# A change to a kernel

A Trainium2 kernel in raw Bass. Each change is traced through the code before it is run; then its result is given, and at the end why.

## The inputs

From the reference program:

~~~python
kernel_name = 'mk_gnn_ffn_d4_gnn_r8_33c211'
~~~

The reference program's inputs, by name, type and shape:

~~~text
x: float32 [256, 768]
src: int32 [4352]
dst: int32 [4352]
edge_type_3: int32 [4352]
L0_gnn_query_embs: float32 [8, 64, 768]
L0_gnn_W_rel1: float32 [3, 768, 768]
L0_gnn_W_root1: float32 [768, 768]
L0_gnn_b1: float32 [768]
L0_gnn_W_rel2: float32 [3, 768, 768]
L0_gnn_W_root2: float32 [768, 768]
L0_gnn_b2: float32 [768]
L0_gnn_Wg: float32 [768, 1536]
L0_gnn_bg: float32 [768]
L0_gnn_Wq: float32 [768, 1536]
L0_gnn_bq: float32 [768]
L0_ffn_router_w: float32 [768, 8]
L0_ffn_w_gate: float32 [8, 768, 768]
L0_ffn_w_up: float32 [8, 768, 768]
L0_ffn_w_down: float32 [8, 768, 768]
L0_ffn_ws_gate: float32 [768, 384]
L0_ffn_ws_up: float32 [768, 384]
L0_ffn_ws_down: float32 [384, 768]
L0_ffn_sg_w: float32 [768, 1]
L0_ffn_sg_b: float32 [1]
L1_gnn_W_fc: float32 [64, 64]
L1_gnn_attn_l: float32 [12, 64]
L1_gnn_attn_r: float32 [12, 64]
L1_gnn_W_res: float32 [64, 64]
L1_ffn_ln1_w: float32 [768]
L1_ffn_ln2_w: float32 [768]
L1_ffn_c_attn_w: float32 [2304, 768]
L1_ffn_c_proj_w: float32 [768, 768]
L1_ffn_w_g: float32 [8, 768]
L1_ffn_c_fc: float32 [8, 768, 3072]
L1_ffn_c_proj_e: float32 [8, 3072, 768]
L2_gnn_W1: float32 [3, 768, 768]
L2_gnn_q1: float32 [768, 4]
L2_gnn_k1: float32 [768, 4]
L2_gnn_b1: float32 [768]
L2_gnn_W2: float32 [3, 768, 768]
L2_gnn_q2: float32 [768, 1]
L2_gnn_k2: float32 [768, 1]
L2_gnn_b2: float32 [768]
L2_ffn_switch_w: float32 [768, 8]
L2_ffn_switch_b: float32 [8]
L2_ffn_w1: float32 [8, 768, 384]
L2_ffn_b1: float32 [8, 384]
L2_ffn_w2: float32 [8, 384, 768]
L2_ffn_b2: float32 [8, 768]
L3_gnn_W: float32 [768, 768]
L3_gnn_b: float32 [768]
L3_ffn_norm1_w: float32 [768]
L3_ffn_Wq: float32 [768, 768]
L3_ffn_Wk: float32 [768, 768]
L3_ffn_Wv: float32 [768, 768]
L3_ffn_Wo: float32 [768, 768]
L3_ffn_norm2_w: float32 [768]
L3_ffn_gate_w: float32 [8, 768]
L3_ffn_Weg: float32 [8, 384, 768]
L3_ffn_Weu: float32 [8, 384, 768]
L3_ffn_Wed: float32 [8, 768, 384]
L3_ffn_Wsg: float32 [768, 768]
L3_ffn_Wsu: float32 [768, 768]
L3_ffn_Wsd: float32 [768, 768]
~~~

## The kernel

This version passes the check below. Parts that the changes do not touch are left out, as marked.

~~~python
import math
from contextlib import ExitStack
import numpy as np
import concourse.bass as bass
from concourse import mybir
F32 = mybir.dt.float32
BF16 = mybir.dt.bfloat16
I32 = mybir.dt.int32
ALU = mybir.AluOpType
ACT = mybir.ActivationFunctionType
AX = mybir.AxisListType
P = 128
T = 256
TC = T // P
D = 768
DC = D // P
HALF = D // 2
NREL = 3
NEDGE = 4352
EC = NEDGE // P
HEADS, HD = 12, 64
RH = 4
QB, QL, QN = 8, 64, T // 8
NEXP = 8
SLOT = 64
WIDE = 128
THIRD = 32
NARROW = 3 * THIRD
# ... lines 29 to 31 left out
NSLOT = 5
# ... lines 33 to 35 left out
        self.make, self.sems, self.now, self.value, self.slot = make, {}, {}, {}, {}
# ... lines 37 to 41 left out
    def mark(self, name, key=0, by=1):
        n = self.now.get(name, 0) + by
        self.now[name] = n
        if not self.counted:
            self.value[name, key] = n
        return self.sem(name), by
    def at(self, name, key=0):
        if self.counted:
            return self.sem(name), self.value[name, key]
        return self.sem(name), 1
# ... lines 52 to 64 left out
class Lane:
    def __init__(self, e, name, counts, ident=None):
        self.e, self.counts, self.met, self.ident = e, counts, {}, ident
# ... lines 68 to 70 left out
    def wait_ge(self, sem, value):
        if self.met.get(sem.name, 0) < value:
            self.e.wait_ge(sem, value)
            self.met[sem.name] = value
# ... lines 75 to 78 left out
    def then(self, ins):
        ins.then_inc(*self.step())
        self.wait_ge(*self.pending)
    def mm(self, out, lhsT, rhs, start, stop):
        return self.e.matmul(out, lhsT, rhs, start=start, stop=stop)
    def tr(self, out, src, n=P):
        return self.e.transpose(out, src, self.ident[0:n, 0:n])
    def tt(self, out, a, b, op):
        return self.e.tensor_tensor(out, a, b, op)
    def ts(self, out, a, s1, op0, s2=None, op1=None):
        if op1 is None:
            return self.e.tensor_scalar(out, a, s1, None, op0)
        return self.e.tensor_scalar(out, a, s1, s2, op0, op1)
# ... lines 92 to 96 left out
    def red(self, out, a, op):
        return self.e.tensor_reduce(out, a, AX.X, op)
    def cp(self, out, a):
        return self.e.tensor_copy(out, a)
    def rec(self, out, a):
        return self.e.reciprocal(out, a)
    def act(self, out, a, f, bias=None, scale=1.0, accum=None):
        kw = {"scale": scale}
        if bias is not None:
            kw["bias"] = bias
        if accum is not None:
            kw["accum_out"] = accum
        return self.e.activation(out, a, f, **kw)
    def copy(self, out, a):
        return self.e.copy(out, a)
    def dma(self, dst, src):
        return self.e.dma_start(dst, src)
def bc(ap, shape):
    return ap.broadcast_to(shape)
def as_tok(buf):
    return buf.rearrange("p c (h n) -> p (c h) n", h=2)
def w3(ap, k, n):
    return ap[:, 0:k * n].rearrange("p (k n) -> p k n", k=k)
def build(nc, dram, out_dram):
    ctx = ExitStack()
    with ctx:
        counts = Counts(lambda name: ctx.enter_context(nc.semaphore(name)))
        mark, at = counts.mark, counts.at
        def sb(name, shape, dt=F32, where=ctx):
            return where.enter_context(nc.sbuf_tensor(name, shape, dt))
        PS = ctx.enter_context(nc.psum_tensor("banks", [P, 8, 512], F32))
        ring = sb("weight_ring", [P, NSLOT, WCOLS])
        x_tok = sb("x_tok", [P, TC, D])
        xn_tok = sb("xn_tok", [P, TC, D])
        xT = sb("xT", [P, DC, T])
        A_ds = sb("A_ds", [P, TC, NREL, T])
        ident = sb("ident", [P, P])
# ... lines 134 to 136 left out
        iota_slot = sb("iota_slot", [P, WIDE])
        before = sb("before", [P, TC, T])
        stat = sb("stat", [P, 64])
# ... lines 140 to 145 left out
        def load(q, key, *parts):
            n = len(q.units)
            slot = n % NSLOT
# ... lines 149 to 157 left out
        def unit(key, start=0, n=None):
            return ring[:, counts.slot.get(key, 0), start:WCOLS if n is None else start + n]
        def loaded(key):
            return at(f"slot{counts.slot.get(key, 0)}_loaded", key)
        def project_T_pe(pe, key, mv, first=True, stop=True):
# ... lines 163 to 169 left out
        def project_tok_pe(pe, key, st, first=True):
# ... lines 171 to 178 left out
        def norm_dve(v, key, dst, src, eps, eps_first=None, center=True, ready=None):
# ... lines 180 to 210 left out
        def idle_products_pe(pe, n, bank=7):
# ... lines 212 to 222 left out
        def tok_to_T_dve(v, key, weight=None):
# ... lines 224 to 231 left out
        def tok_to_T_act(a, key, weight=None):
# ... lines 233 to 305 left out
        def small_logits_pe(pe, key, src_T, w, n, bias=None):
# ... lines 307 to 386 left out
        hT = xT
# ... lines 388 to 430 left out
        def query_split_act(a, n):
            bank, c, col, r_ = 4 + n % 4, n // 2, slice(n % 2 * HALF, (n % 2 + 1) * HALF), rest[:, n % 2, :]
# ... lines 433 to 436 left out
        def query_split_dve(v, n):
            bank, c, col, r_ = 4 + n % 4, n // 2, slice(n % 2 * HALF, (n % 2 + 1) * HALF), rest[:, n % 2, :]
# ... lines 439 to 616 left out
        def gate_pe(pe, l):
# ... lines 618 to 643 left out
            pe.wait_ge(*loaded(("Wqh", l)))
            pe.wait_ge(*loaded(("Wqi", l)))
# ... lines 646 to 677 left out
        def gate_act(a, l):
            for c in range(TC):
                a.wait_ge(*(at("unit_free", ("Wgh", l)) if c else at("node_ps", (l, "rows"))))
# ... lines 681 to 687 left out
            for step in range(2 * QB * DC):
# ... lines 689 to 691 left out
                bank = step_bank(l, step)
                a.wait_ge(*at("summed", (l, step)))
                a.act(PS[:, bank:bank + 2, :], PS[:, bank:bank + 2, :], ACT.Sigmoid).then_inc(*mark("attended", (l, step)))
# ... lines 695 to 703 left out
        def gate_dve(v, l):
# ... lines 705 to 722 left out
            for it in range(QB * DC):
                f, b = divmod(it, QB)
                w = work[:, it % 2, :]
                for q in range(2):
                    step = 2 * it + q
                    bank = step_bank(l, step)
# ... lines 729 to 742 left out
            for g in range(DC // 2):
# ... lines 744 to 746 left out
                v.tt(hT[:, o2, :], hT[:, o2, :], gth[:, o2, :], ALU.add).then_inc(*mark("gated", (l, g)))
# ... lines 748 to 769 left out
        def L0_gnn_act(a):
# ... lines 771 to 779 left out
            a.copy(selg[:], sel_f).then_inc(*mark("sel_cast"))
# ... lines 781 to 800 left out
        def L0_gnn_pe(pe):
# ... lines 802 to 806 left out
            for c in range(TC):
                for f in range(DC):
                    if c == 0 and f % 2 == 0:
                        pe.wait_ge(*at("gated", (1, f // 2)))
# ... lines 811 to 828 stand in the diff
                    "over": sb(f"{stage}_over", [P, TC, NEXP], F32, st),
                    "over_all": sb(f"{stage}_over_all", [P, NEXP, T], F32, st),
                    "over_row": sb(f"{stage}_over_row", [16, T], F32, st),
                    "over_h": sb(f"{stage}_over_h", [P, 2, T], F32, st),
                    "piece": sb(f"{stage}_piece", [P, 3, D], F32, st),
                    "slot": sb(f"{stage}_slots", [P, TC, NEXP], F32, st),
                    "gt": sb(f"{stage}_gates", [P, TC, 16], F32, st),
                    "sc": [sb(f"{stage}_route{i}", [P, TC, NEXP], F32, st) for i in range(5)],
                    "weight": None, "hc": hc_n, "stage": stage, "gate_w": gate_w, "up_w": up_w, "down_w": down_w}
        def select_dve(v, B, e):
            s, b, slot, mask, gate, S = B["stage"], e % 2, B["slot"], B["sc"][1], B["gt"], B["S"]
# ... lines 840 to 994 stand in the diff
                    c0 = HALF if g == 3 else 0
                    t = pe.mm(PS[THIRD * g:THIRD * (g + 1), bank, 0:HALF], rows(k, min(g, 2)), w[:, k, c0:c0 + HALF],
                              k == 0, k == n - 1)
            t.then_inc(*last)
        def narrow_part_pe(pe, bank, col, shift, rows, w, n, last):
            for k in range(n):
                for g in range(4):
                    c0 = HALF + g // 2 * (HALF // 2)
                    o = col + (shift if g < 2 else 0)
# ... lines 1004 to 1019 stand in the diff
        def packed_turn_pe(pe, B, e):
            s = B["stage"]
            pe.wait_ge(*at("xd_dve", (s, e)))
            for c in range(TC):
                t = pe.tr(PS[0:NARROW, 7, c * P:(c + 1) * P], B["S"][:, e % 2, 1, c, :])
            if e == 1:
                pe.wait_ge(*at("worst", s))
                t = pe.tr(PS[0:1, 7, T:T + P], stat[:, 52:53])
            t.then_inc(*mark("routed_cb_ps", (s, e)))
        def packed_hidden_pe(pe, B, e):
            s, h = B["stage"], B["h"]
            pe.wait_ge(*at("routed_h", (s, e, 0)))
            for j in range(3):
                pe.tr(PS[:, 5, j * P:(j + 1) * P], h[:, j * P:(j + 1) * P])
            pe.wait_ge(*at("routed_h", (s, e, 1)))
            for z in range(2):
                own = slice(SLOT * z, SLOT * (z + 1))
                c0 = HALF + (0 if z else 3 * SLOT)
# ... lines 1038 to 1044 stand in the diff
            return B["hT"][:, c0:c0 + THIRD]
        def packed_combine_pe(pe, B, e):
            s, b = B["stage"], e % 2
            pe.wait_ge(*at("cbT", (s, e)))
            wait_expert_out(pe, B, e)
            for c in range(TC):
                for hf in range(2):
                    pe.mm(PS[:, 2 * c + hf, 0:HALF], B["cbT"][0:NARROW, e % 3, c * P:(c + 1) * P],
                          B["out"][0:NARROW, b, hf * HALF:(hf + 1) * HALF], False, False)
        def packed_pe(pe, B):
# ... lines 1055 to 1057 left out
            for e in range(NEXP):
                gkey, ukey, dkey = (B[n](e)[0] for n in ("gate_w", "up_w", "down_w"))
                gw, uw, dw = (w3(unit(key), DC, D) for key in (gkey, ukey, dkey))
                def xd(k, z):
                    return B["xd"][:, e % 2, k, THIRD * z:THIRD * (z + 1)]
                wait_xd(pe, B, e)
                pe.wait_ge(*loaded(gkey))
# ... lines 1065 to 1068 left out
                pe.wait_ge(*loaded(ukey))
                wide_part_pe(pe, 5, xd, uw, DC, mark("routed_up", (s, e, 0)))
                pe.wait_ge(*at("routed_silu", (s, e, 1)))
# ... lines 1072 to 1079 left out
                pe.wait_ge(*loaded(dkey))
                pe.wait_ge(*at("hidden_T_act", (s, e)))
                pe.wait_ge(*at("hidden_T_dve", (s, e)))
                if e + 1 < NEXP:
                    pe.wait_ge(*at("cbT", (s, e + 1)))
                if e == 0:
                    pe.wait_ge(*at("flag", s))
                wide_part_pe(pe, 7, lambda o, z: hidden_block(B, o, z), dw, hc, mark("routed_down", (s, e)))
                narrow_part_pe(pe, 6, 0, 0, lambda o, z: hidden_block(B, o, z), dw, hc, mark("unit_free", dkey))
            packed_combine_pe(pe, B, NEXP - 1)
        def packed_xd(lane, B, e, engine):
# ... lines 1091 to 1100 stand in the diff
                if e + 1 < NEXP:
                    select_dve(v, B, e + 1)
                if e == 0:
                    overflow_dve_worst(v, B)
                v.wait_ge(*at("routed_silu", (s, e, 0)))
                v.wait_ge(*at("routed_up", (s, e, 0)))
                v.tt(h[:, 0:HALF], PS[:, 5, 0:HALF], B["silu"][:, 0:HALF], ALU.mult).then_inc(*mark("routed_h", (s, e, 0)))
                v.wait_ge(*at("routed_silu", (s, e, 1)))
                v.wait_ge(*at("unit_free", B["up_w"](e)[0]))
                v.tt(h[:, HALF:HALF + T], PS[:, 6, T:2 * T], B["silu"][:, HALF:HALF + T],
                     ALU.mult).then_inc(*mark("routed_h", (s, e, 1)))
                if e + 1 < NEXP:
                    packed_xd(v, B, e + 1, "dve")
                v.wait_ge(*at("hidden_turned", (s, e)))
# ... lines 1115 to 1131 stand in the diff
                a.wait_ge(*at("unit_free", B["gate_w"](e)[0]))
                a.act(silu[:, HALF:HALF + T], PS[:, 6, 0:T], ACT.Silu).then_inc(*mark("routed_silu", (s, e, 1)))
                if e + 1 < NEXP:
                    packed_xd(a, B, e + 1, "act")
# ... lines 1136 to 1147 stand in the diff
            for o in range(hc):
                bank = 4 + o % 4
                if o >= 4:
                    pe.wait_ge(*at("shared_h", (key, o - 4)))
                pe.wait_ge(*loaded(gkey))
                for k in range(DC):
                    t = pe.mm(PS[:, bank, 0:T], gw[:, k, o * P:(o + 1) * P], xT[:, k, :], k == 0, k == DC - 1)
                if o == hc - 1 and gkey != ukey:
                    t.then_inc(*mark("unit_free", gkey))
                pe.wait_ge(*loaded(ukey))
# ... lines 1158 to 1161 left out
                else:
                    t.then_inc(*mark("unit_free", ukey))
            dw = w3(unit(down_u, 0, hc * D), hc, D)
            pe.wait_ge(*loaded(down_u))
# ... lines 1166 to 1172 left out
        def shared_act(a, key, hc, ukey, tmp):
            for o in range(hc):
                a.wait_ge(*(at("shared_up", (key, o)) if o < hc - 1 else at("unit_free", ukey)))
                a.act(tmp[:, o % 4, :], PS[:, 4 + o % 4, 0:T], ACT.Silu).then_inc(*mark("shared_silu", (key, o)))
        def shared_dve(v, key, hc, h, tmp, scale):
            for o in range(hc):
                v.wait_ge(*at("shared_silu", (key, o)))
                t = v.tt(h[:, o, :], PS[:, 4 + o % 4, T:2 * T], tmp[:, o % 4, :], ALU.mult)
                if scale is not None:
                    v.then(t)
                    t = v.tt(h[:, o, :], h[:, o, :], scale, ALU.mult)
# ... lines 1184 to 1190 stand in the diff
            v.then(v.tt(over[:], over[:], gate, ALU.mult))
# ... lines 1192 to 1199 stand in the diff
            lane.wait_ge(*at("flag", s))
            taken = lane.e.value_load(B["flag"][0:1, 0:1], min_val=0, max_val=1)
            with lane.e.If(taken > 0):
# ... lines 1203 to 1207 left out
        def over_sp(q, B):
            s = B["stage"]
            for e in range(NEXP):
                for o in range(B["hc"]):
# ... lines 1212 to 1215 left out
                        q.dma(B["piece"][:, i, :].rearrange("p (k n) -> p k n", k=DC),
                              src[e].rearrange("p (k n) -> p k n", k=DC)[:, :, o * P:(o + 1) * P]
                              ).then_inc(*mark(f"{s}_over_pieces", (e, o), 16))
# ... lines 1219 to 1227 stand in the diff
                t = pe.tr(PS[0:NEXP, 4, c * P:(c + 1) * P], B["over"][:, c, :])
            t.then_inc(*mark(f"{s}_over_ps", "cols"))
            pe.wait_ge(*at(f"{s}_over_sb", "row"))
# ... lines 1231 to 1253 left out
        def over_dve(v, B):
            s = B["stage"]
            v.wait_ge(*at(f"{s}_over_ps", "cols"))
            v.cp(B["over_row"][0:NEXP, :], PS[0:NEXP, 4, 0:T]).then_inc(*mark(f"{s}_over_sb", "row"))
            v.cp(as_tok(over_rows(B)), acc_tok).then_inc(*mark(f"{s}_over_sb", "acc"))
            for r in range(NEXP):
                v.wait_ge(*at(f"{s}_over_ps", ("spread", r)))
                v.cp(B["over_all"][:, r, :], PS[:, 6 + r % 2, 0:T]).then_inc(*mark(f"{s}_over_sb", ("spread_dve", r)))
# ... lines 1262 to 1271 left out
        def over_act(a, B):
            s = B["stage"]
            for eo in range(NEXP * B["hc"]):
                a.wait_ge(*at(f"{s}_over_ps", ("up", eo)))
                a.act(B["over_h"][:, 0, :], PS[:, 4, 0:T], ACT.Silu).then_inc(*mark(f"{s}_over_silu", eo))
        def over_pool(g, B):
# ... lines 1278 to 1284 stand in the diff
            shared_h0 = sb("shared_h", [P, DC // 2, T], F32, st)
            shared_t0 = sb("silu", [P, 4, T], F32, st)
        R0_PARTS = (("L0s", 0), ("L0s", DC * HALF))
        def L0_ffn_sp(q):
            for e in range(NEXP):
                load(q, ("L0g", e), dram["L0_ffn_w_gate"][e])
                load(q, ("L0u", e), dram["L0_ffn_w_up"][e])
                load(q, ("L0d", e), dram["L0_ffn_w_down"][e])
# ... lines 1293 to 1312 left out
        def L0_ffn_act(a):
# ... lines 1314 to 1322 left out
            a.act(alpha, alpha, ACT.Exp, scale=-1.0).then_inc(*mark("shared_alpha"))
# ... lines 1324 to 1329 left out
        def L0_ffn_dve(v):
# ... lines 1331 to 1352 left out
            v.tt(oh1, oh1, oh2, ALU.add).then_inc(*mark("mask", "L0_ffn"))
            v.wait_ge(*at("mask", "L0_ffn"))
# ... lines 1355 to 1383 left out
        def edge_exp_act(a, key, unit_, E, neg_max):
            a.wait_ge(*at("edge_max", (key, unit_)))
            a.act(E, E, ACT.Exp, bias=neg_max, scale=-1.0).then_inc(*mark("edge_exp", (key, unit_)))
# ... lines 1387 to 1471 left out
        def L1_gnn_act(a):
            a.wait_ge(*at("gat_vec_ps"))
            a.wait_ge(*at("gat_vec_zero"))
            for k in range(2):
                own = slice(HD * k, HD * (k + 1))
# ... lines 1477 to 1515 left out
        def L1_gnn_dve(v):
# ... lines 1517 to 1550 left out
            own = y_mid[:].rearrange("p c (g h e) -> p (c g) h e", g=2, e=HD)
# ... lines 1552 to 1607 left out
        def heads_pe(pe, key, units, qT_, kT_, v_, Pm, PT, dg, causal):
            def scores(f):
# ... lines 1610 to 1618 left out
                for c in range(TC):
                    n = keys_of(c, causal)
                    for j in range(2):
                        own = slice(HD * j, HD * (j + 1))
# ... lines 1623 to 1699 left out
        def heads_dve(v, key, units, dsts, Pm, PT, dg, causal):
            def largest(h):
# ... lines 1702 to 1705 left out
                else:
                    for c in range(TC):
                        n = keys_of(c, True)
                        t = v.e.tensor_tensor_reduce(out=Pm[:, h, c, 0:n], in0=s[:, c, 0:n], in1=causal[:, c, 0:n],
                                                     scale=-1.0, scalar=3.0e38, op0=ALU.add, op1=ALU.min,
# ... lines 1711 to 1767 left out
        def cb_copies(lane, key, cbT, engine):
            cp = lane.copy if engine == "act" else lane.cp
# ... lines 1770 to 1773 left out
        def dispatched_dve(v, key, xdT, cbT, width, weight=None):
            dispatched_copies(v, key, xdT, "dve", weight, width)
            cb_copies(v, key, cbT, "dve")
        def dispatched_act(a, key, xdT, cbT, width, weight=None):
# ... lines 1778 to 1846 left out
        def L1_ffn_pe(pe):
# ... lines 1848 to 1869 left out
            for e in range(NEXP + 1):
                for u in range(HID):
# ... lines 1872 to 1887 left out
                    if e:
# ... lines 1889 to 1894 left out
                        for k in range(DC):
                            for h in range(2):
                                at0 = k % 3 * P + k // 3 * SLOT
# ... lines 1898 to 2003 left out
        def vec_turn_pe(pe, l, r):
            n, b = 2 * RGAT_HEADS[l], vec_bank(l, r)
            pe.wait_ge(*at("gat_vec", ("rows", l, r)))
            for s in range(2):
                own = slice(HD * s, HD * s + n)
# ... lines 2009 to 2011 left out
        def vec_rows_act(a, l, r):
            n, b = 2 * RGAT_HEADS[l], vec_bank(l, r)
            a.wait_ge(*at("unit_free", ("rgat_in", l, r)))
            for s in range(2):
                own = slice(HD * s, HD * s + n)
# ... lines 2017 to 2026 left out
        def rgat_pe(pe, l, qkw, next_qkw=None):
            nh = RGAT_HEADS[l]
            key = ("L2_gnn", l)
            rows = NREL * nh
# ... lines 2031 to 2219 left out
        def rgat_dve(v, l):
            nh = RGAT_HEADS[l]
            key = ("L2_gnn", l)
            rows = NREL * nh
# ... lines 2224 to 2339 left out
        def L2_ffn_pe(pe):
# ... lines 2341 to 2368 left out
            def down(e):
                wb = w3(unit(("L2w", e), DC * HALF), 3, D)
                bank = hidden_bank_of(e // 2) if e % 2 else 4
# ... lines 2372 to 2377 left out
                for k in range(3):
                    for h in range(2):
                        at0 = k * P + e % 2 * SLOT
# ... lines 2381 to 2407 left out
        def L2_ffn_pool(g):
            norm_pool(g, "L2_ffn")
            g.wait_ge(*at("degree"))
            g.tt(dinv3, deg3, stat[:, 62:64], ALU.pow).then_inc(*mark("dinv"))
        def L2_ffn_dve(v):
# ... lines 2413 to 2422 left out
            v.ts(stat[:, 42:44], m, -1.0, ALU.mult).then_inc(*mark("logits", "L2_ffn"))
# ... lines 2424 to 2453 left out
            t.then_inc(*mark("S", "L2_ffn"))
# ... lines 2455 to 2473 left out
            for c in range(TC):
                x2 = as_tok(x_tok[:])[:, 2 * c:2 * c + 2, :]
                v.tt(x2, acc_tok[:, 2 * c:2 * c + 2, :], x2, ALU.add).then_inc(*mark("rows", ("L2_ffn_out", c)))
        with ExitStack() as st:
            agg3 = sb("gcn_aggT", [P, DC, T], F32, st)
        def gcn_matrix_dve(v):
# ... lines 2480 to 2484 left out
            v.red(deg3, A3[:], ALU.add).then_inc(*mark("degree"))
# ... lines 2486 to 2491 left out
        def L3_gnn_pe(pe):
# ... lines 2493 to 2499 left out
            pe.wait_ge(*at("rows", ("L2_ffn_out", 1)))
# ... lines 2501 to 2505 left out
            for k in range(TC):
                pe.wait_ge(*at("rows", ("L3_gnn", k)))
# ... lines 2508 to 2513 left out
            pe.wait_ge(*loaded("L3_gnn"))
# ... lines 2515 to 2522 left out
        def agg3_copy(lane, g, engine):
            lane.wait_ge(*at("agg3_ps", g))
            o, s = agg3[:, 2 * g:2 * g + 2, :].rearrange("p a t -> p (a t)"), PS[:, 4 + g, :]
            if engine == "act":
                lane.copy(o, s).then_inc(*mark("agg3_act"))
            else:
                lane.cp(o, s).then_inc(*mark("agg3_dve", g))
# ... lines 2530 to 2544 left out
        with ExitStack() as st0:
# ... lines 2546 to 2553 left out
            with ExitStack() as st:
                R3 = routed_buffers(st, "r3", DC // 2, lambda e: (("L3gu", e), 0), lambda e: (("L3gu", e), DC * HALF),
# ... lines 2556 to 2572 left out
        def L3_ffn_pe(pe):
# ... lines 2574 to 2580 left out
            pe.wait_ge(*at("rows", ("L3_ffn_y", 1)))
# ... lines 2582 to 2588 left out
            pe.wait_ge(*ready)
            small_logits_pe(pe, "L3_ffn", xT, gw, NEXP)
            pe.wait_ge(*at("kept", ("L3_ffn_y", 1)))
# ... lines 2592 to 2598 stand in the diff
            (nw, gw), ready = smalls("L3_ffn")
            a.wait_ge(*ready)
            keep_act(a, "L3_ffn", 0, x_tok, "L3_ffn_1")
# ... lines 2602 to 2604 left out
            qkv_copies(a, "L3_ffn", QKV3, (qT3, kT3), (0, 1), "act", -1.0 / math.sqrt(HD))
            heads_act(a, "L3_ffn", QKV3, (qT3, kT3, v3), xT, Pm3, PT3, False)
            keep_act(a, "L3_ffn_y", 0, y3, "L3_ffn_2")
# ... lines 2608 to 2614 stand in the diff
            a.copy(as_tok(x_tok[:])[:, 0:2, :], acc_tok[:, 0:2, :]).then_inc(*mark("kept", "out"))
        def L3_ffn_pool(g):
            norm_pool(g, "L3_ffn_1")
            inner_norm_pool(g, "L3_ffn_y")
            norm_pool(g, "L3_ffn_2")
            taken_branch(g, R3, over_pool)
        def L3_ffn_dve(v):
# ... lines 2622 to 2637 left out
            v1, v2, z = stat[:, 44:46], stat[:, 46:48], stat[:, 48:50]
            top2(v, oh1, oh2, probs, v1, v2, tm, s2)
            v.then(v.tt(z, v1, v2, ALU.add))
            v.then(v.ts(z, z, 1e-20, ALU.add))
            v.then(v.rec(z, z))
            v.tt(oh1, oh1, oh2, ALU.add).then_inc(*mark("mask", "L3_ffn"))
            v.wait_ge(*at("mask", "L3_ffn"))
# ... lines 2645 to 2651 stand in the diff
            v.cp(as_tok(x_tok[:])[:, 2:4, :], acc_tok[:, 2:4, :]).then_inc(*mark("rows", "out"))
        def sync_program(q):
            L0_gnn_sp(q)
# ... lines 2655 to 2662 left out
            q.wait_ge(*at("rows", "out"))
# ... lines 2664 to 2746 left out
def _rows(w):
# ... lines 2748 to 2815 left out
~~~

## The check

Each version is built for the chip and then run in the instruction-level simulator with its race detector on. The run must end, and the outputs must be finite and agree with the reference within bounds. A version can fail by a data race, a semaphore race, a deadlock, NaN or inf, wrong values, a read of memory that it has not written, or a refusal by the build. The simulator fills memory that was never written with NaN and refuses most reads of bytes that still belong to an earlier tile.

## Change 1, to the kernel above

~~~diff
--- before.py
+++ after.py
@@ -811,18 +811,14 @@
                     t = pe.mm(PS[:, 2 * c + f // 3, f % 3 * P:(f % 3 + 1) * P], hT[:, f, c * P:(c + 1) * P], ident[:],
                               False, f % 3 == 2)
                 t.then_inc(*mark("turned_back", ("gate", 1, c)))
-        def routed_buffers(st, stage, hc_n, gate_w, up_w, down_w, wide=WIDE):
-            if wide == NARROW:
-                own = {"h": sb(f"{stage}_h", [P, HALF + T], F32, st),
-                       "hT": sb(f"{stage}_hT", [P, 512 + SLOT], F32, st),
-                       "silu": sb(f"{stage}_silu", [P, HALF + T], F32, st),
-                       "rows": sb(f"{stage}_rows", [P, TC, D], F32, st)}
-            else:
-                own = {"h": sb(f"{stage}_h", [P, 2, DC, WIDE], F32, st),
-                       "silu": sb(f"{stage}_silu", [P, 2, WIDE], F32, st)}
-            return {**own, "wide": wide,
-                    "xd": sb(f"{stage}_xd", [P, 2, DC, wide], F32, st),
-                    "S": sb(f"{stage}_S", [P, 2, 2, TC, wide], F32, st),
+        def routed_buffers(st, stage, hc_n, gate_w, up_w, down_w):
+            inner = HALF + T if hc_n == DC else T + NARROW
+            return {"h": sb(f"{stage}_h", [P, inner], F32, st),
+                    "hT": sb(f"{stage}_hT", [P, NARROW * hc_n], F32, st),
+                    "silu": sb(f"{stage}_silu", [P, inner], F32, st),
+                    "rows": sb(f"{stage}_rows", [P, TC, D], F32, st),
+                    "xd": sb(f"{stage}_xd", [P, 2, DC, NARROW], F32, st),
+                    "S": sb(f"{stage}_S", [P, 2, 2, TC, NARROW], F32, st),
                     "cbT": sb(f"{stage}_cbT", [P, 3, T], F32, st),
                     "out": sb(f"{stage}_out", [P, 2, D], F32, st),
                     "flag": flags[stage],
@@ -840,155 +836,18 @@
             if e >= 2:
                 v.wait_ge(*at("routed_cb_ps", (s, e - 2)))
             for c in range(TC):
-                t = v.ts(S[:, b, 0, c, :], iota_slot[:, 0:B["wide"]], slot[:, c, e:e + 1], ALU.is_equal, mask[:, c, e:e + 1],
+                t = v.ts(S[:, b, 0, c, :], iota_slot[:, 0:NARROW], slot[:, c, e:e + 1], ALU.is_equal, mask[:, c, e:e + 1],
                          ALU.mult)
             v.then(t)
             for c in range(TC):
                 t = v.ts(S[:, b, 1, c, :], S[:, b, 0, c, :], gate[:, c, e:e + 1], ALU.mult)
             t.then_inc(*mark("selected", (s, e)))
-        def dispatch_pe(pe, B, e):
-            s, b = B["stage"], e % 2
-            pe.wait_ge(*at("selected", (s, e)))
-            if e >= 2:
-                wait_expert_out(pe, B, e - 2)
-            for f in range(DC):
-                for c in range(TC):
-                    t = pe.mm(PS[:, 6 + f // 3, (f % 3) * WIDE:(f % 3 + 1) * WIDE], xn_tok[:, c, f * P:(f + 1) * P],
-                              B["S"][:, b, 0, c, :], c == 0, c == TC - 1)
-                if f % 3 == 2:
-                    t.then_inc(*mark("dispatched", (s, e, f // 3)))
-        def dispatch_dve(v, B, e):
-            s, b = B["stage"], e % 2
-            v.wait_ge(*at("dispatched", (s, e, 0)))
-            o, i = B["xd"][:, b, 0:3, :], w3(PS[:, 6, :], 3, WIDE)
-            if B["weight"] is None:
-                t = v.cp(o, i)
-            else:
-                t = v.tt(o, i, bc(B["weight"][:, 0:3].unsqueeze(2), [P, 3, WIDE]), ALU.mult)
-            t.then_inc(*mark("xd_dve", (s, e)))
-        def dispatch_act(a, B, e):
-            s, b = B["stage"], e % 2
-            a.wait_ge(*at("dispatched", (s, e, 1)))
-            o, i = B["xd"][:, b, 3:6, :], w3(PS[:, 7, :], 3, WIDE)
-            if B["weight"] is None:
-                t = a.copy(o, i)
-            else:
-                for k in range(3):
-                    t = a.act(o[:, k, :], i[:, k, :], ACT.Copy, scale=B["weight"][:, 3 + k:4 + k])
-            t.then_inc(*mark("xd_act", (s, e)))
         def wait_xd(pe, B, e):
             pe.wait_ge(*at("xd_dve", (B["stage"], e)))
             pe.wait_ge(*at("xd_act", (B["stage"], e)))
         def wait_expert_out(pe, B, e):
             pe.wait_ge(*at("expert_out_dve", (B["stage"], e)))
             pe.wait_ge(*at("expert_out_act", (B["stage"], e)))
-        def up_bank(B, e, o):
-            return e * (B["hc"] + 1) + 1 + o
-        def wait_up_bank(pe, B, n):
-            if n >= 0:
-                e, o = n // (B["hc"] + 1), n % (B["hc"] + 1) - 1
-                if o < 0 and e == 1:
-                    pe.wait_ge(*at("flag", B["stage"]))
-                pe.wait_ge(*(at("cbT", (B["stage"], e)) if o < 0 else at("routed_h", (B["stage"], e, o))))
-        def turn_pe(pe, B, e):
-            n = up_bank(B, e, -1)
-            wait_up_bank(pe, B, n - 2)
-            for c in range(TC):
-                t = pe.tr(PS[:, 4 + n % 2, c * P:(c + 1) * P], B["S"][:, e % 2, 1, c, :])
-            if e == 1:
-                pe.wait_ge(*at("worst", B["stage"]))
-                t = pe.tr(PS[0:1, 4 + n % 2, T:T + P], stat[:, 52:53])
-            t.then_inc(*mark("routed_cb_ps", (B["stage"], e)))
-        def turn_act(a, B, e):
-            a.wait_ge(*at("routed_cb_ps", (B["stage"], e)))
-            a.copy(B["cbT"][:, e % 2, :], PS[:, 4 + up_bank(B, e, -1) % 2, 0:T]).then_inc(*mark("cbT", (B["stage"], e)))
-        def combine_pe(pe, B, e):
-            s, b = B["stage"], e % 2
-            pe.wait_ge(*at("cbT", (s, e)))
-            wait_expert_out(pe, B, e)
-            for c in range(TC):
-                for hf in range(2):
-                    pe.mm(PS[:, 2 * c + hf, 0:HALF], B["cbT"][:, b, c * P:(c + 1) * P],
-                          B["out"][:, b, hf * HALF:(hf + 1) * HALF], False, False)
-        def up_ready(B, e, o):
-            return at("routed_up", (B["stage"], e, o)) if o < B["hc"] - 1 else at("unit_free", B["up_w"](e)[0])
-        def routed_pe(pe, B):
-            s, hc = B["stage"], B["hc"]
-            dispatch_pe(pe, B, 0)
-            turn_pe(pe, B, 0)
-            for e in range(NEXP):
-                b = e % 2
-                (gkey, g0), (ukey, u0), (dkey, d0) = B["gate_w"](e), B["up_w"](e), B["down_w"](e)
-                gw, uw = (w3(unit(key, at0, DC * hc * P), DC, hc * P) for key, at0 in ((gkey, g0), (ukey, u0)))
-                wait_xd(pe, B, e)
-                for o in range(hc):
-                    n = up_bank(B, e, o)
-                    wait_up_bank(pe, B, n - 2)
-                    pe.wait_ge(*loaded(gkey))
-                    for k in range(DC):
-                        t = pe.mm(PS[:, 4 + n % 2, 0:WIDE], gw[:, k, o * P:(o + 1) * P], B["xd"][:, b, k, :], k == 0,
-                                  k == DC - 1)
-                    if o == hc - 1 and gkey != ukey:
-                        t.then_inc(*mark("unit_free", gkey))
-                    pe.wait_ge(*loaded(ukey))
-                    for k in range(DC):
-                        t = pe.mm(PS[:, 4 + n % 2, WIDE:2 * WIDE], uw[:, k, o * P:(o + 1) * P], B["xd"][:, b, k, :],
-                                  k == 0, k == DC - 1)
-                    if o < hc - 1:
-                        t.then_inc(*mark("routed_up", (s, e, o)))
-                    else:
-                        t.then_inc(*mark("unit_free", ukey))
-                    if o == 0 and e > 0:
-                        combine_pe(pe, B, e - 1)
-                if e + 1 < NEXP:
-                    dispatch_pe(pe, B, e + 1)
-                    turn_pe(pe, B, e + 1)
-                dw = w3(unit(dkey, d0, hc * D), hc, D)
-                pe.wait_ge(*loaded(dkey))
-                if e + 1 < NEXP:
-                    wait_xd(pe, B, e + 1)
-                for o in range(hc):
-                    pe.wait_ge(*at("routed_h", (s, e, o)))
-                    for hf in range(2):
-                        t = pe.mm(PS[:, 6 + hf, 0:HALF], B["h"][:, b, o, :], dw[:, o, hf * HALF:(hf + 1) * HALF], o == 0,
-                                  o == hc - 1)
-                t.then_inc(*mark("unit_free", dkey))
-            combine_pe(pe, B, NEXP - 1)
-        def routed_dve(v, B):
-            s, hc = B["stage"], B["hc"]
-            select_dve(v, B, 0)
-            dispatch_dve(v, B, 0)
-            for e in range(NEXP):
-                if e + 1 < NEXP:
-                    select_dve(v, B, e + 1)
-                if e == 0:
-                    overflow_dve_worst(v, B)
-                for o in range(hc):
-                    n = up_bank(B, e, o)
-                    v.wait_ge(*at("routed_silu", (s, e, o)))
-                    v.tt(B["h"][:, e % 2, o, :], PS[:, 4 + n % 2, WIDE:2 * WIDE], B["silu"][:, n % 2, :],
-                         ALU.mult).then_inc(*mark("routed_h", (s, e, o)))
-                if e + 1 < NEXP:
-                    dispatch_dve(v, B, e + 1)
-                if e == 0:
-                    overflow_dve_flag(v, B)
-                v.wait_ge(*at("unit_free", B["down_w"](e)[0]))
-                v.cp(B["out"][:, e % 2, 0:HALF], PS[:, 6, 0:HALF]).then_inc(*mark("expert_out_dve", (s, e)))
-        def routed_act(a, B):
-            s, hc = B["stage"], B["hc"]
-            dispatch_act(a, B, 0)
-            turn_act(a, B, 0)
-            for e in range(NEXP):
-                for o in range(hc):
-                    n = up_bank(B, e, o)
-                    a.wait_ge(*up_ready(B, e, o))
-                    a.act(B["silu"][:, n % 2, :], PS[:, 4 + n % 2, 0:WIDE],
-                          ACT.Silu).then_inc(*mark("routed_silu", (s, e, o)))
-                if e + 1 < NEXP:
-                    dispatch_act(a, B, e + 1)
-                    turn_act(a, B, e + 1)
-                a.wait_ge(*at("unit_free", B["down_w"](e)[0]))
-                a.copy(B["out"][:, e % 2, HALF:D], PS[:, 7, 0:HALF]).then_inc(*mark("expert_out_act", (s, e)))
         def wide_part_pe(pe, bank, rows, w, n, last):
             for k in range(n):
                 for g in range(4):
@@ -1004,16 +863,18 @@
                     t = pe.mm(PS[THIRD * g:THIRD * (g + 1), bank, o:o + HALF // 2], rows(k, g % 2),
                               w[:, k, c0:c0 + HALF // 2], k == 0, k == n - 1)
             t.then_inc(*last)
+        def second_bank(B):
+            return 4 if B["hc"] == DC else 6
         def packed_dispatch_pe(pe, B, e):
             s, b = B["stage"], e % 2
             pe.wait_ge(*at("selected", (s, e)))
             if e >= 2:
                 wait_expert_out(pe, B, e - 2)
             for f in range(DC):
-                if f == 3 and e:
+                if f == 3 and e and B["hc"] == DC:
                     pe.wait_ge(*at("routed_silu", (s, e - 1, 0)))
                 for c in range(TC):
-                    t = pe.mm(PS[:, 4 if f >= 3 else 7, f % 3 * NARROW:(f % 3 + 1) * NARROW],
+                    t = pe.mm(PS[:, second_bank(B) if f >= 3 else 7, f % 3 * NARROW:(f % 3 + 1) * NARROW],
                               xn_tok[:, c, f * P:(f + 1) * P], B["S"][:, b, 0, c, :], c == 0, c == TC - 1)
                 if f % 3 == 2:
                     t.then_inc(*mark("dispatched", (s, e, f // 3)))
@@ -1038,7 +899,9 @@
                 pe.mm(PS[own, 6, 0:SLOT], h[own, c0:c0 + SLOT], ident[own, own], True, True)
             pe.tr(PS[:, 5, 3 * P:4 * P], h[:, HALF + SLOT:HALF + 3 * SLOT]).then_inc(*mark("hidden_turned", (s, e)))
         def hidden_block(B, o, z):
-            if z == 2:
+            if B["hc"] < DC:
+                c0 = 3 * SLOT + THIRD * o if z == 2 else (0, P, SLOT)[o] + THIRD * z
+            elif z == 2:
                 c0 = o % 3 * P + (SLOT if o < 3 else NARROW)
             else:
                 c0 = (0, P, 2 * P, 3 * P, 4 * P, 3 * P + SLOT)[o] + THIRD * z
@@ -1091,10 +954,17 @@
             s, half = B["stage"], 1 if engine == "act" else 0
             lane.wait_ge(*at("dispatched", (s, e, half)))
             o = B["xd"][:, e % 2, 3 * half:3 * half + 3, :]
-            i = w3(PS[:, 4 if half else 7, :], 3, NARROW)
-            (lane.copy(o, i) if half else lane.cp(o, i)).then_inc(*mark("xd_" + engine, (s, e)))
+            i = w3(PS[:, second_bank(B) if half else 7, :], 3, NARROW)
+            if B["weight"] is None:
+                t = lane.copy(o, i) if half else lane.cp(o, i)
+            elif half:
+                for k in range(3):
+                    t = lane.act(o[:, k, :], i[:, k, :], ACT.Copy, scale=B["weight"][:, 3 + k:4 + k])
+            else:
+                t = lane.tt(o, i, bc(B["weight"][:, 0:3].unsqueeze(2), [P, 3, NARROW]), ALU.mult)
+            t.then_inc(*mark("xd_" + engine, (s, e)))
         def packed_dve(v, B):
-            s, h, out = B["stage"], B["h"], B["out"]
+            s, h = B["stage"], B["h"]
             select_dve(v, B, 0)
             packed_xd(v, B, 0, "dve")
             for e in range(NEXP):
@@ -1115,17 +985,28 @@
                 v.cp(B["hT"][:, 512:512 + SLOT], PS[:, 6, 0:SLOT]).then_inc(*mark("hidden_T_dve", (s, e)))
                 if e == 0:
                     overflow_dve_flag(v, B)
-                v.wait_ge(*at("routed_down", (s, e)))
-                v.cp(out[2 * THIRD:3 * THIRD, e % 2, HALF:D], PS[3 * THIRD:P, 7, 0:HALF])
-                v.wait_ge(*at("unit_free", B["down_w"](e)[0]))
-                v.cp(out[0:SLOT, e % 2, 3 * HALF // 2:D], PS[SLOT:P, 6, 0:HALF // 2]).then_inc(*mark("expert_out_dve", (s, e)))
+                expert_out_dve(v, B, e)
+        def expert_out_dve(v, B, e):
+            s, out = B["stage"], B["out"]
+            v.wait_ge(*at("routed_down", (s, e)))
+            v.cp(out[2 * THIRD:3 * THIRD, e % 2, HALF:D], PS[3 * THIRD:P, 7, 0:HALF])
+            v.wait_ge(*at("unit_free", B["down_w"](e)[0]))
+            v.cp(out[0:SLOT, e % 2, 3 * HALF // 2:D], PS[SLOT:P, 6, 0:HALF // 2]).then_inc(*mark("expert_out_dve", (s, e)))
+        def expert_out_act(a, B, e):
+            s, out = B["stage"], B["out"]
+            a.wait_ge(*at("routed_down", (s, e)))
+            a.copy(out[0:NARROW, e % 2, 0:HALF], PS[0:NARROW, 7, 0:HALF])
+            a.wait_ge(*at("unit_free", B["down_w"](e)[0]))
+            a.copy(out[0:SLOT, e % 2, HALF:3 * HALF // 2], PS[0:SLOT, 6, 0:HALF // 2]
+                   ).then_inc(*mark("expert_out_act", (s, e)))
+        def cb_copy(a, B, e):
+            s = B["stage"]
+            a.wait_ge(*at("routed_cb_ps", (s, e)))
+            a.copy(B["cbT"][0:NARROW, e % 3, :], PS[0:NARROW, 7, 0:T]).then_inc(*mark("cbT", (s, e)))
         def packed_act(a, B):
-            s, silu, out = B["stage"], B["silu"], B["out"]
+            s, silu = B["stage"], B["silu"]
             packed_xd(a, B, 0, "act")
-            def cb_copy(e):
-                a.wait_ge(*at("routed_cb_ps", (s, e)))
-                a.copy(B["cbT"][0:NARROW, e % 3, :], PS[0:NARROW, 7, 0:T]).then_inc(*mark("cbT", (s, e)))
-            cb_copy(0)
+            cb_copy(a, B, 0)
             for e in range(NEXP):
                 a.wait_ge(*at("routed_gate", (s, e)))
                 a.act(silu[:, 0:HALF], PS[:, 4, 0:HALF], ACT.Silu).then_inc(*mark("routed_silu", (s, e, 0)))
@@ -1136,12 +1017,101 @@
                 a.wait_ge(*at("hidden_turned", (s, e)))
                 a.copy(B["hT"][:, 0:512], PS[:, 5, :]).then_inc(*mark("hidden_T_act", (s, e)))
                 if e + 1 < NEXP:
-                    cb_copy(e + 1)
-                a.wait_ge(*at("routed_down", (s, e)))
-                a.copy(out[0:NARROW, e % 2, 0:HALF], PS[0:NARROW, 7, 0:HALF])
-                a.wait_ge(*at("unit_free", B["down_w"](e)[0]))
-                a.copy(out[0:SLOT, e % 2, HALF:3 * HALF // 2], PS[0:SLOT, 6, 0:HALF // 2]
-                       ).then_inc(*mark("expert_out_act", (s, e)))
+                    cb_copy(a, B, e + 1)
+                expert_out_act(a, B, e)
+        def both_pe(pe, B, e):
+            s, key = B["stage"], B["gate_w"](e)[0]
+            w = unit(key).rearrange("p (u k n) -> p u k n", u=2, k=DC)
+            x = B["xd"][:, e % 2, :, :]
+            wait_xd(pe, B, e)
+            pe.wait_ge(*loaded(key))
+            for k in range(DC):
+                for g in range(4):
+                    c0, o = (HALF // 2, 0) if g >= 2 else (0, SLOT)
+                    out = PS[THIRD * g:THIRD * (g + 1), 4, :].rearrange("p (u n) -> p u n", u=2)
+                    t = pe.mm(out[:, :, o:o + HALF // 2], x[:, k, THIRD * (g % 2):THIRD * (g % 2 + 1)],
+                              w[:, :, k, c0:c0 + HALF // 2], k == 0, k == DC - 1)
+            t.then_inc(*mark("routed_up", (s, e, 0)))
+            for k in range(DC):
+                blocks = w[:, :, k, :].rearrange("p u (c g i) -> p u c g i", c=3, g=4)
+                for g in range(4):
+                    t = pe.mm(PS[THIRD * g:THIRD * (g + 1), 5, 0:2 * NARROW], x[:, k, 2 * THIRD:3 * THIRD],
+                              blocks[:, :, :, g, :], k == 0, k == DC - 1)
+            t.then_inc(*mark("unit_free", key))
+        def both_turn_pe(pe, B, e):
+            s, h = B["stage"], B["h"]
+            pe.wait_ge(*at("routed_h", (s, e, 1)))
+            pe.tr(PS[:, 5, 0:P], h[:, SLOT:3 * SLOT])
+            for z in range(2):
+                own = slice(SLOT * z, SLOT * (z + 1))
+                c0 = 0 if z else 3 * SLOT
+                pe.mm(PS[own, 5, P:P + SLOT], h[own, c0:c0 + SLOT], ident[own, own], True, True)
+            for o in range(3):
+                for g in range(4):
+                    own = slice(THIRD * g, THIRD * (g + 1))
+                    t = pe.mm(PS[own, 5, 3 * SLOT + THIRD * o:3 * SLOT + THIRD * (o + 1)],
+                              h[own, T + THIRD * o:T + THIRD * (o + 1)], ident[own, own], True, True)
+            t.then_inc(*mark("hidden_turned", (s, e)))
+        def both_experts_pe(pe, B):
+            s, hc = B["stage"], B["hc"]
+            packed_dispatch_pe(pe, B, 0)
+            packed_turn_pe(pe, B, 0)
+            for e in range(NEXP):
+                dkey = B["down_w"](e)[0]
+                dw = w3(unit(dkey), hc, D)
+                both_pe(pe, B, e)
+                if e + 1 < NEXP:
+                    packed_dispatch_pe(pe, B, e + 1)
+                both_turn_pe(pe, B, e)
+                if e + 1 < NEXP:
+                    packed_turn_pe(pe, B, e + 1)
+                if e:
+                    packed_combine_pe(pe, B, e - 1)
+                pe.wait_ge(*loaded(dkey))
+                pe.wait_ge(*at("hidden_T_act", (s, e)))
+                if e + 1 < NEXP:
+                    pe.wait_ge(*at("cbT", (s, e + 1)))
+                    pe.wait_ge(*at("xd_act", (s, e + 1)))
+                if e == 0:
+                    pe.wait_ge(*at("flag", s))
+                wide_part_pe(pe, 7, lambda o, z: hidden_block(B, o, z), dw, hc, mark("routed_down", (s, e)))
+                narrow_part_pe(pe, 6, 0, 0, lambda o, z: hidden_block(B, o, z), dw, hc, mark("unit_free", dkey))
+            packed_combine_pe(pe, B, NEXP - 1)
+        def both_dve(v, B):
+            s, h, out, silu = B["stage"], B["h"], B["out"], B["silu"]
+            select_dve(v, B, 0)
+            packed_xd(v, B, 0, "dve")
+            for e in range(NEXP):
+                if e + 1 < NEXP:
+                    select_dve(v, B, e + 1)
+                if e == 0:
+                    overflow_dve_worst(v, B)
+                v.wait_ge(*at("routed_silu", (s, e, 0)))
+                v.tt(h[:, 0:T], PS[:, 4, T:2 * T], silu[:, 0:T], ALU.mult)
+                v.wait_ge(*at("routed_silu", (s, e, 1)))
+                v.tt(h[:, T:T + NARROW], PS[:, 5, NARROW:2 * NARROW], silu[:, T:T + NARROW],
+                     ALU.mult).then_inc(*mark("routed_h", (s, e, 1)))
+                if e + 1 < NEXP:
+                    packed_xd(v, B, e + 1, "dve")
+                if e == 0:
+                    overflow_dve_flag(v, B)
+                expert_out_dve(v, B, e)
+        def both_act(a, B):
+            s, silu = B["stage"], B["silu"]
+            packed_xd(a, B, 0, "act")
+            cb_copy(a, B, 0)
+            for e in range(NEXP):
+                a.wait_ge(*at("routed_up", (s, e, 0)))
+                a.act(silu[:, 0:T], PS[:, 4, 0:T], ACT.Silu).then_inc(*mark("routed_silu", (s, e, 0)))
+                a.wait_ge(*at("unit_free", B["gate_w"](e)[0]))
+                a.act(silu[:, T:T + NARROW], PS[:, 5, 0:NARROW], ACT.Silu).then_inc(*mark("routed_silu", (s, e, 1)))
+                if e + 1 < NEXP:
+                    packed_xd(a, B, e + 1, "act")
+                a.wait_ge(*at("hidden_turned", (s, e)))
+                a.copy(B["hT"][:], PS[:, 5, 0:NARROW * B["hc"]]).then_inc(*mark("hidden_T_act", (s, e)))
+                if e + 1 < NEXP:
+                    cb_copy(a, B, e + 1)
+                expert_out_act(a, B, e)
         def shared_pe(pe, key, hc, gate_u, up_u, down_u, h):
             (gkey, g0), (ukey, u0) = gate_u, up_u
             gw, uw = (w3(unit(k_, at0, DC * hc * P), DC, hc * P) for k_, at0 in ((gkey, g0), (ukey, u0)))
@@ -1184,7 +1154,7 @@
                 t.then_inc(*mark("shared_h", (key, o)))
         def overflow_dve_worst(v, B):
             s, over, slot, mask, gate = B["stage"], B["over"], B["slot"], B["sc"][1], B["gt"][:, :, 0:NEXP]
-            v.then(v.ts(over[:], slot[:], float(B["wide"]), ALU.is_ge))
+            v.then(v.ts(over[:], slot[:], float(NARROW), ALU.is_ge))
             v.then(v.tt(over[:], over[:], mask[:], ALU.mult))
             v.red(stat[:, 52:53], over[:].rearrange("p c e -> p (c e)"), ALU.max).then_inc(*mark("worst", s))
             v.wait_ge(*at("worst", s))
@@ -1192,8 +1162,7 @@
         def overflow_dve_flag(v, B):
             s = B["stage"]
             v.wait_ge(*at("cbT", (s, 1)))
-            bank = 7 if B["wide"] == NARROW else 4 + up_bank(B, 1, -1) % 2
-            v.then(v.red(stat[0:1, 53:54], PS[0:1, bank, T:T + P], ALU.max))
+            v.then(v.red(stat[0:1, 53:54], PS[0:1, 7, T:T + P], ALU.max))
             v.cp(B["flag"][:], stat[0:1, 53:54]).then_inc(*mark("flag", s))
         def taken_branch(lane, B, body):
             s = B["stage"]
@@ -1219,9 +1188,7 @@
                     q.dma(B["piece"][:, 2, :], B["down_src"][e][:, o * D:(o + 1) * D]
                           ).then_inc(*mark(f"{s}_over_pieces", (e, o), 16))
         def over_rows(B):
-            if B["wide"] == NARROW:
-                return B["rows"][:]
-            return B["xd"][:].rearrange("p b k t -> p (b k t)").rearrange("p (c n) -> p c n", c=TC)
+            return B["rows"][:]
         def over_pe(pe, B):
             s = B["stage"]
             for c in range(TC):
@@ -1278,7 +1245,7 @@
             pass
         with ExitStack() as st:
             R0 = routed_buffers(st, "r0", DC, lambda e: (("L0g", e), 0), lambda e: (("L0u", e), 0),
-                                lambda e: (("L0d", e), 0), NARROW)
+                                lambda e: (("L0d", e), 0))
             R0.update(gate_src=dram["L0_ffn_w_gate"], up_src=dram["L0_ffn_w_up"], down_src=dram["L0_ffn_w_down"])
             alphas = sb("alpha_all", [P, 1, T], F32, st)
             alpha_row = sb("gates_row", [16, T], F32, st)
@@ -2592,7 +2559,7 @@
             residual_pe(pe, x_tok, True)
             residual_pe(pe, y3, False)
             slots_pe(pe, "L3_ffn", R3["sc"][1])
-            routed_pe(pe, R3)
+            both_experts_pe(pe, R3)
             shared_pe(pe, "r3", DC, ("L3sg", 0), ("L3su", 0), "L3sd", shared_h3)
             taken_branch(pe, R3, over_pe)
         def L3_ffn_act(a):
@@ -2608,7 +2575,7 @@
             tok_to_T_act(a, "L3_ffn_2", nw[:, 1, :])
             keep_act(a, "L3_ffn_y", 1, y3, "L3_ffn_2")
             softmax8_act(a, "L3_ffn", R3["sc"][0][:])
-            routed_act(a, R3)
+            both_act(a, R3)
             shared_act(a, "r3", DC, "L3su", shared_t3)
             taken_branch(a, R3, over_act)
             a.wait_ge(*at("unit_free", "L3sd"))
@@ -2645,7 +2612,7 @@
             v.then(v.tt(tm, oh1, probs, ALU.mult))
             v.then(v.tt(gt[:, :, 0:NEXP], tm, bc(z.unsqueeze(2), [P, TC, NEXP]), ALU.mult))
             slots_dve(v, "L3_ffn", R3["slot"][:])
-            routed_dve(v, R3)
+            both_dve(v, R3)
             shared_dve(v, "r3", DC, shared_h3, shared_t3, None)
             taken_branch(v, R3, over_dve)
             v.wait_ge(*at("unit_free", "L3sd"))
~~~

### Trace

1. Hunks in order.
 - `routed_buffers`: always NARROW; for R3 (`hc_n` = 3) `h` is [P, 352], `hT` [P, 288], `silu` [P, 352], plus `rows`; `xd` and `S` are 96 wide.
 - `select_dve`: `iota_slot` is cut to 96. The old `dispatch_*`, `turn_*`, `combine_pe` and `routed_*` are removed, with `wait_up_bank`.
 - `second_bank`: 4 for R0, 6 for R3; the `routed_silu` wait in the dispatch is now only for `hc == DC`.
 - `hidden_block`: a new column map for `hc < DC`.
 - `packed_xd`: takes the weight scale and bank 6 or 4.
 - `expert_out_*` and `cb_copy` are factored out.
 - `both_pe`, `both_turn_pe`, `both_experts_pe`, `both_dve`, `both_act` are new: banks 4, 5, 6, 7.
 - Overflow: threshold 96, flag read from bank 7; `over_rows` gives `rows`.
 - L3 calls are switched to the new functions.

2. Space. Old R3 words: h 1536, silu 256, xd 1536, S 1024 = 4352. New: 352 + 288 + 352 + 1536 + 1152 + 768 = 4448. Growth is 384 bytes a partition, small; the total cannot be formed.

3. Is the gate/up product placed correctly? `w` is [P, 2, 6, 384]. For g = 0, 1, hidden 0..191 go to columns 64..255 of each half of bank 4; for g = 2, 3, hidden 192..383 go to columns 0..191. Each matmul moves 2 × 192 = 384 columns inside one bank. Every g has its own quadrant, so `k == 0` clears only its own bits. In bank 5, `blocks[:, :, :, g, :]` is 2 × 3 × 32 = 192 columns: gate at 0..95, up at 96..191, hidden c·128 + 32g + i. The three free dimensions fit the operand. `silu[:, 0:T]` also reads 64 columns per partition half that these matmuls leave alone; they hold older stage data.

4. Do those stale columns reach the result? `both_turn_pe` takes `h[:, 64:192]`, valid in all partitions, then `h[0:64, 192:256]` and `h[64:128, 0:64]`, both valid. The stale corners are never selected. The transpose gives chunk 0 in columns 0..63 and chunk 2 (192 + 64 + j = 256 + j) in 64..127; the two 64-row pieces give chunk 1 in 128..191. `(0, P, SLOT)[o]` agrees. For z = 2, partition 32g + i at 192 + 32o holds hidden 128o + 32g + i, which `3 * SLOT + THIRD * o` reads. 128 + 64 + 96 = 288 columns, exactly what `hT` copies.

5. Small tiles in bank 5: row tile 32g writes quadrant g. The Trainium skill's PSUM page reports the error for different row tiles of one tiling mode into one bank and quadrant; these quadrants are disjoint, and the 64-row pieces are of another tiling mode than the later 32-row ones in the same quadrants. No conflict is shown.

6. Reuse of `h`, `silu`, banks 4 and 5. Trip 0: ACT reads bank 4 after `routed_up`, DVE after `routed_silu` 0; ACT reads bank 5 after `unit_free`, DVE after `routed_silu` 1. PE writes bank 5 again after `routed_h`. Trip 1's writes to bank 4 follow that wait on PE, and ACT's next `silu` write follows `routed_up` (1, 0), hence DVE's reads. `hT` is overwritten only after `hidden_turned` of the next trip, which follows the down products in PE order. Ordered.

7. Bank 6. The dispatch for e + 1 writes it after `xd_act` of 0 (trip 0, through `wait_xd`) or after both `expert_out` marks of e − 1. The down product waits for `xd_act` of e + 1. Ordered on first, middle and last trips; on trip 7 no dispatch follows.

8. Bank 7, middle trip e = 3. `packed_dispatch_pe(4)` waits for `expert_out_*` of 2. ACT made `cb_copy(3)` before `expert_out_act(2)`, and PE had waited for `cbT` 3 before the down product of 2. Every reader is done. Trip 7 has only the down product; it follows `cbT` 7, which PE waited for on trip 6.

9. Bank 7, trip 0. PE issues `packed_dispatch_pe(0)` and `packed_turn_pe(0)`; the latter writes `PS[0:NARROW, 7, 0:256]` and marks `routed_cb_ps` 0. ACT runs `packed_xd(a, B, 0, "act")`, marks `xd_act` 0, and only then `cb_copy(a, B, 0)` reads `PS[0:NARROW, 7, 0:T]` and marks `cbT` 0. PE goes on with `both_pe(0)`, then `packed_dispatch_pe(1)`, whose first matmuls write `PS[:, 7, 0:288]`. Does anything make PE wait for `cbT` 0?

10. Candidates, each tested.
 - `wait_xd(pe, B, 0)` waits for `xd_act` 0, which ACT posts before the copy.
 - `loaded(key)` is a weight DMA.
 - `selected` 1 comes from DVE; `select_dve(1)` has only the `if e >= 2` wait, and DVE had waited just for `dispatched` and its own marks.
 - `if e >= 2: wait_expert_out` does not fire for e = 1.
 - `if f == 3 and e and B["hc"] == DC` is now off for R3, and would come after the bank 7 writes anyway.
 - The first PE wait that implies the copy is `routed_h` in `both_turn_pe(0)`, after the dispatch of 1.
 Nothing orders ACT's read of bank 7 before PE's overwrite.

11. Was there a closing wait elsewhere? In `packed_pe` the printed wait on `routed_silu` (s, e, 1) puts ACT past `cb_copy(0)`, though the position of its dispatch is in left-out lines. The removed R3 code turned into banks 4 and 5 under `wait_up_bank`. The new sequence moves the turn to bank 7 and has neither. Same bank and quadrants 0 to 2, different engines: also the collision case of the PSUM page. The many matmuls of `both_pe(0)` make an actual overlap unlikely in time, but duration is no ordering.

12. Deadlock. PE waits for `flag` after the turn of 1; DVE's flag waits for `cbT` 1, ACT needs `routed_cb_ps` 1, which needs `worst`, posted early on DVE. No cycle. The flag reads bank 7 columns 256..383, and the down product waits for it. `out` and `cbT` rows 0..95 are written before `packed_combine_pe` reads them.

13. Weighing. The layout algebra, reuse of banks 4 to 6 and the progress of the engines hold. The missing order between `cb_copy(0)` and `packed_dispatch_pe(1)` exists on every schedule as an unordered pair, so the race detector is expected to report it in the L3 stage. The smaller risk is a build objection to the 4-D moving operand.

Verdict before the run: it fails with a data race (chance of passing: 12 in 100).

### Result

The version failed with a data race.

~~~text
PsumBankConflict: PSUM bank conflict (core 0): PE WRITE(banks) and the earlier Activation READ(banks) both use PSUM bank 7, partitions 0-31, and nothing orders them: the earlier instruction is Activation instruction #696 and engine PE is only synchronized with Activation instructions through #695.
Prior Instruction I-11140 : ACT TensorCopy wait:S[routed_cb_ps]>=9 out=[dt.float32@r3_cbT_set:[[768, 96], [1, 256]]] in=[dt.float32@banks_set+3584:[[4096, 96], [1, 256]]]  update:S[cbT]++1
Current Instruction I-8310 :  PE Matmult wait:S[selected]>=10 out=[dt.float32@banks_set+3584:[[4096, 128], [1, 96]]] in=[dt.float32@r3_S_set+384:[[768, 128], [1, 96]], dt.float32@xn_tok_set:[[1536, 128], [1, 128]]] start_tensor_calc=True stop_tensor_calc=False tile_size=(128, 128) tile_position=(0, 0) 
~~~

## Trying a fix

Step 9 found this fault, and step 10 excluded the other waits: Activation instruction #696 is `cb_copy(a, B, 0)`, one beyond #695, which `xd_act` 0 covers. The PE write waiting for `selected` >= 10 is `packed_dispatch_pe(pe, B, 1)`. PE needs `cbT` 0 before it.

~~~diff
--- before.py
+++ after.py
@@ -1062,4 +1062,5 @@
                 both_pe(pe, B, e)
                 if e + 1 < NEXP:
+                    pe.wait_ge(*at("cbT", (s, e)))
                     packed_dispatch_pe(pe, B, e + 1)
                 both_turn_pe(pe, B, e)
~~~

The wait puts the copy of trip 0 before the first bank 7 write of trip 1. Its mark needs only `routed_cb_ps` 0, issued earlier by PE, so no cycle arises. Later trips already met it at the previous down product, and no space is added. The remaining risk is a hidden second fault: the mixed 64-row and 32-row tiles in bank 5, or the 4-D operand. The other bank reuses appear ordered, so passing is likely. Chance of passing: 85 in 100.

The patched version passed the check.

The pass confirms that PE lacked a wait on `cbT` 0; the patched version was not run on a chip. The patch cures the fault: only the necessary wait at e = 0 is new. Standing before `both_pe(pe, B, e)` it would serve too, but would also order that product after the copy, which is not needed. Two forecast points are false: "of trip 1" is expert 1's dispatch, issued in trip 0, and the mark also follows `packed_xd`, hence `dispatched` (s, 0, 1).

## Why change 1 failed

By the PSUM page of the Trainium skill, two engines on one bank and quadrant must be ordered; overlapping accesses raise `PSUM_COLLISION` and can give the reader wrong data. Before the change R3 turned expert 0 into bank 4, and `wait_up_bank` made PE wait for `cbT` 0 before bank 4's next product, at o = 1. A chip has no order in the failing version either; no chip run shows whether the two accesses overlap.

The trace in hindsight. The forecast before the run was right. Steps 9 and 10 decided it: each PE wait before expert 1's dispatch was tested against `cb_copy(0)`, and none covers it.

Step 11 is false in "turned into banks 4 and 5": with `hc` = 3, `up_bank(B, e, -1)` is 4e, so `4 + n % 2` is always bank 4. This does not touch the finding. Step 11 also rested on left-out lines of `packed_pe` for R0's order, and said so.

The patched version's pass settles, for the simulator, the doubts about the 4-D moving operand, space, the column map of steps 3 and 4, and deadlock. It does not settle for a chip step 5's row tiles: a 64-row piece and a later 32-row piece share quadrants of bank 5.

To carry over. When a PSUM result is moved to a bank that another product reuses, and its last reader is on another engine than the next writer, walk the first trip separately and find a wait that implies that the read has finished. A guard such as `if e >= 2`, or a mark the reader's engine posts before that read, does not cover it.
